# A change to a kernel

A Trainium2 kernel in raw Bass. Each change is traced through the code before it is run; then its result is given, and at the end why.

## The inputs

The reference program's inputs, by name, type and shape:

~~~text
x: float32 [16, 64, 128]
ctx_1024: float32 [16, 64, 128]
mask_BxS2_bk0: bool [16, 64]
L0_attn_x_proj_mu: float32 [128]
L0_attn_xl_w1: float32 [32, 128]
L0_attn_xl_w2: float32 [160, 32]
L0_attn_xl_b2: float32 [160]
L0_attn_x_out_w: float32 [128, 160]
L0_attn_x_bias: float32 [5, 128]
L0_attn_r_w: float32 [64, 128]
L0_attn_w_w1: float32 [64, 128]
L0_attn_w_w2: float32 [64, 64]
L0_attn_w_b: float32 [64]
L0_attn_k_w: float32 [64, 128]
L0_attn_v_w: float32 [128, 128]
L0_attn_g_w: float32 [128, 128]
L0_attn_bonus: float32 [4, 16]
L0_attn_gn_weight: float32 [128]
L0_attn_gn_bias: float32 [128]
L0_attn_o_w: float32 [128, 128]
L0_xattn_W_Q: float32 [128, 128]
L0_xattn_b_Q: float32 [128]
L0_xattn_W_K: float32 [128, 128]
L0_xattn_b_K: float32 [128]
L0_xattn_W_V: float32 [128, 128]
L0_xattn_b_V: float32 [128]
L0_xattn_W_O: float32 [128, 128]
L0_xattn_b_O: float32 [128]
L0_ffn_router_w1: float32 [128, 128]
L0_ffn_router_w2: float32 [128, 16]
L0_ffn_w1: float32 [16, 128, 256]
L0_ffn_w2: float32 [16, 128, 256]
L0_ffn_w3: float32 [16, 256, 128]
~~~

## The kernel

This version passes the check below. Parts that the changes do not touch are left out, as marked.

~~~python
from contextlib import ExitStack
import concourse.bass as bass
from concourse import mybir
F32 = mybir.dt.float32
BF16 = mybir.dt.bfloat16
U8 = mybir.dt.uint8
U32 = mybir.dt.uint32
F32R = mybir.dt.float32r
ALU = mybir.AluOpType
ACT = mybir.ActivationFunctionType
AX_X = mybir.AxisListType.X
P = 128
B, S, D = 16, 64, 128
NPAIR = B // 2
HP = NPAIR // 2
HT = HP * P
NH, DK, DV = 4, 16, 32
XH, XD = 16, 8
R = 32
E, DFF, CAP = 16, 256, 32
EG = 4
EPS = 1e-5
MASKED = -1e30
KRING = 2
WARM0 = 9
WARM = [18, 6, 3]
WRING = 4
ROWS = [0, 1]
GATHER = [(0, 0), (1, 0), (0, 1), (1, 1)]
GBANK = [2, 3, 4, 5]
GACT = [4] * (NPAIR // 2) + [3] * (NPAIR // 2)
AFTER = [dict(oT=6, proj=7, x2T=6, hr=7, lg=6), dict(oT=4, proj=5, x2T=4, hr=5, lg=7)]
TAIL = [dict(o=0, oT=2, proj=3, x1T=2, q=3), dict(o=7, oT=6, proj=7, x1T=6, q=7)]
TURN = [5] * 13 + [0, 1, 2]
LEVELS = [1, 2, 4, 8, 16, 32]
def decoder_kernel(nc, ap, cols, out):
    with ExitStack() as ctx:
        def sb(name, shape, dt=F32):
            return ctx.enter_context(nc.sbuf_tensor(name, shape, dt))
        def sem(name):
            return ctx.enter_context(nc.semaphore(name))
        def sbuf(stack):
            return lambda name, shape, dt=F32: stack.enter_context(nc.sbuf_tensor(name, shape, dt))
        wb = sb("wb", [P, ap["wb"].shape[1]])
        cb = sb("cb", [P, ap["cb"].shape[1]], BF16)
        zeros = sb("zeros", [P, 512], BF16)
        minus_half = sb("minus_half", [P, HP])
        eps = sb("eps", [P, 1])
        res = sb("res", [P, 2, HP, D])
        stats = sb("stats", [P, 2, HP, 6])
        mv = sb("mv", [P, 2, HP, 2])
        veps = sb("veps", [P, 2, HP])
        std = sb("std", [P, 2, HP])
        rstd = sb("rstd", [P, 2, HP])
        x1 = sb("x1", [P, 2, HP, D])
        x2 = sb("x2", [P, 2, HP, D])
        x3 = x1
        ew = sb("ew", [P, WRING, 3, DFF])
        topf = sb("topf", [P, 2, CAP])
        topw = sb("topw", [P, 2, CAP])
        didx = sb("didx", [P, 2, E, CAP], BF16)
        pcol = sb("pcol", [P, 2, 2, 4, 8])
        with ExitStack() as attention:
            sa = sbuf(attention)
            oatt = sa("oatt", [P, NPAIR, XH, XD])
            oT = sa("oT", [P, 2, HT])
            xTn = sa("xTn", [P, 2, HT])
            hr = sa("hr", [P, 2, HT])
            lmax = sa("lmax", [P, 2])
            lexp = sa("lexp", [P, 2, S])
            lsum = sa("lsum", [P, 2])
            lrec = sa("lrec", [P, 2])
            pr = sa("pr", [P, 2, 2, S])
            topv = sa("topv", [P, 2, CAP])
            topi = sa("topi", [P, 2, CAP], U32)
            tsum = sa("tsum", [P, 2])
            dwgt = sa("dwgt", [P, 2, E, CAP])
            w0 = sa("w0", [P, ap["w0"].shape[1]])
            wa = sa("wa", [P, ap["wa"].shape[1]])
# ... lines 80 to 127 left out
        x2l = sb("x2l", [P, 2, HP, D], F32R)
        pick = sb("pick", [P, 2, E * CAP], F32R)
        xh = sb("xh", [P, E, B, CAP], F32R)
        xl = sb("xl", [P, E, B, CAP], F32R)
        wh = sb("wh", [P, 3, 3, DFF], F32R)
        wl = sb("wl", [P, 3, 3, DFF], F32R)
        def const(name):
            pack, rows, at, n = cols[name]
            return {"w0": w0, "wa": wa, "wb": wb, "cb": cb}[pack][0:rows, at:at + n]
        ident = const("ident")
        ps = ctx.enter_context(nc.psum_tensor("ps", [P, 8, 512], F32))
        def bank(hf, i):
            return ps[:, 4 * hf + i, :]
        ld_x, ld_w0, ld_wa, ld_xtm, ld_ctx, ld_wb = [sem(f"ld_x{hf}") for hf in range(2)], sem("ld_w0"), sem("ld_wa"), sem("ld_xtm"), sem("ld_ctx"), sem("ld_wb")
        ld_c, ld_e = sem("ld_c"), [sem(f"ld_e{q}") for q in range(2)]
        stored = sem("stored")
        dve_chain, pool_chain, act_chain = sem("dve_chain"), sem("pool_chain"), sem("act_chain")
        names = """zeros_done zeroed lerp_done low1_mm low1_done mix_mm mixA_done mixB_done x2_mm muls_done
            r_mm k_mm w1_mm wlow_done w2_mm expw_done tot_ready v_mm g_mm v_done gate_t_done gate_done
            kbonus_done kmix_done kdecay_done rx_ready lvl_mm eps_done att_done upd_r upd_k upd_t o_mm gcen_done gsq_done gvar_done
            gstd_done ghalf_done gw_done gb_done gcw_done gout_done oT_mm oT_done proj_mm var_done std_done veps_done rstd_done x1_done x1b_done x1T_mm x1T_done
            kv_mm kc_done vhead_done khead_done const_done q_mm qdiag_done s_mm scen_done smax_done prob_done pT_mm
            pT_done pv_mm oatt_done x2_done x2T_mm x2T_done hr_mm th_done hr_done lg_mm lmax_done lexp_done top_done
            didx_done topw_done dwgt_done row_mm pick_done xg_mm xg_done col_mm pcol_done eq_done place_done
            gate_mm wh_done wl_done hh_done hl_done x2h_done x2l_done y_act xg_act xg_dve up_mm sg_done hid_done y_mm yT_done yTT_mm y_done moe_mm x3_done""".split()
        s = {n: sem(n) for n in names}
        delta_done = [sem(f"delta_done{hf}") for hf in range(2)]
        shifted = [sem(f"shifted{hf}") for hf in range(2)]
        block = ctx.enter_context(nc.Block())
        @block.sync
        def _(sp):
            for hf in range(2):
                sp.dma_start(xT[:, 8 * hf:8 * hf + 8].rearrange("p b s -> p (b s)"), ap["xT"][:, HT * hf:HT * hf + HT]).then_inc(ld_x[hf], 16)
            sp.dma_start(ctxT[:].rearrange("p a b s -> p (a b s)"), ap["ctxT"]).then_inc(ld_ctx, 16)
            sp.dma_start(wb[:], ap["wb"]).then_inc(ld_wb, 16)
            sp.dma_start(cb[:], ap["cb"]).then_inc(ld_c, 16)
            sp.dma_start(key_mask[:], ap["key_mask"]).then_inc(ld_c, 16)
            sp.dma_start(x_tm[:], ap["x"].rearrange("(n a) s d -> (a s) n d", a=2)).then_inc(ld_xtm, 16)
            for k in range(E // 2):
                if 2 * k >= WRING:
                    sp.wait_ge(s["wl_done"], 2 * k - WRING + 2)
                at = 2 * k % WRING
                sp.dma_start(ew[:, at:at + 2].rearrange("p e w f -> p (e w f)"), ap["ew"][:, 2 * k * 3 * DFF:(2 * k + 2) * 3 * DFF]).then_inc(ld_e[k % 2], 16)
            for u in range(4):
                sp.wait_ge(s["x3_done"], 2 * u + 2)
                sp.dma_start(out[4 * u:4 * u + 4].rearrange("(n a) s d -> (a s) n d", a=2),
                             x3[:, u // 2, 2 * (u % 2):2 * (u % 2) + 2]).then_inc(stored, 16)
            sp.wait_ge(stored, 64)
        def token_delta(engine, hf):
            engine.wait_ge(ld_x[hf], 16)
            bs = slice(8 * hf, 8 * hf + 8)
            engine.tensor_tensor(delta[:, bs, 1:S], xT[:, bs, 0:S - 1], xT[:, bs, 1:S], ALU.subtract).then_inc(delta_done[hf], 1)
            engine.tensor_scalar(delta[:, bs, 0:1], xT[:, bs, 0:1], -1.0, None, ALU.mult).then_inc(delta_done[hf], 1)
        @block.tensor
        def _(pe):
            def stay_warm(n, b):
                for _ in range(n):
                    pe.matmul(ps[:, b, :], zeros[:, 0:P], zeros[:], start=True, stop=True)
            pe.wait_ge(s["zeros_done"], 1)
            stay_warm(WARM0, 7)
            pe.wait_ge(ld_w0, 16)
            for hf in range(2):
                pe.wait_ge(s["lerp_done"], hf + 1)
                pe.matmul(bank(hf, 0), const("xl_w1T"), lerp[:, hf, :], start=True, stop=True).then_inc(s["low1_mm"], 1)
            for hf in range(2):
                pe.wait_ge(s["low1_done"], hf + 1)
                pe.matmul(bank(hf, 1), const("xl_w2T")[:, 0:P], low1[:, hf, :], start=True, stop=True).then_inc(s["mix_mm"], 1)
                pe.matmul(bank(hf, 2), const("xl_w2T")[:, P:], low1[:, hf, :], start=True, stop=True).then_inc(s["mix_mm"], 1)
            slot = [0, 3, 1, 2, 0]
            pe.wait_ge(ld_wa, 16)
            for n in range(5):
                for hf in range(2):
# ... lines 200 to 203 left out
                    if n == 4:
                        pe.wait_ge(s["muls_done"], hf + 1)
                    pe.matmul(bank(hf, slot[n]), const("xout")[:, n * D:(n + 1) * D], (mixA if n < 4 else mixB)[:, hf, :],
                              start=True, stop=True).then_inc(s["x2_mm"], 1)
            def split(n, hf, w, b, at):
                src = shiftd[:, hf, n, :].rearrange("p (n a s) -> p a n s", a=2, s=S)
                for par in range(2):
                    mm = pe.matmul(bank(hf, b)[64 * par:64 * par + 64, at:at + HP * S], w, src[:, par],
                                   start=True, stop=True)
                return mm
            for hf in range(2):
                pe.wait_ge(shifted[hf], 1)
                pe.wait_ge(s["muls_done"], 2 + hf + 1)
                split(0, hf, const("r_wT"), 3, 0).then_inc(s["r_mm"], 1)
            for hf in range(2):
                pe.wait_ge(shifted[hf], 2)
                pe.wait_ge(s["muls_done"], 4 + hf + 1)
                pe.matmul(bank(hf, 1)[0:64, :], const("w_w1T"), shiftd[:, hf, 1, :], start=True, stop=True).then_inc(s["w1_mm"], 1)
            for hf in range(2):
                pe.wait_ge(shifted[hf], 3)
                pe.wait_ge(s["rx_ready"], hf + 1)
                split(2, hf, const("k_wT"), 3, HP * S).then_inc(s["k_mm"], 1)
            for hf in range(2):
                pe.wait_ge(s["wlow_done"], hf + 1)
# ... lines 228 to 239 left out
            def gates(hf):
                pe.wait_ge(shifted[hf], 5)
                for n in range(HP):
                    mm = pe.matmul(bank(hf, 0)[:, n * D:(n + 1) * D], shiftd[:, hf, 4, n * P:(n + 1) * P], const("g_wT"),
                                   start=True, stop=True)
                mm.then_inc(s["g_mm"], 1)
            def context_keys(hf):
                if hf == 0:
                    pe.wait_ge(ld_ctx, 16)
                    pe.wait_ge(ld_wb, 16)
                pe.wait_ge(s["expw_done"], hf + 1)
                for g in range(2):
                    for par in range(2):
                        mm = pe.matmul(bank(hf, 1)[64 * par:64 * par + 64, g * 256:(g + 1) * 256], const("W_K")[:, 64 * g:64 * g + 64],
                                       ctxT[:, HP * hf:HP * hf + HP, par, :], start=True, stop=True)
                mm.then_inc(s["kv_mm"], 1)
            def context_values(hf):
                pe.wait_ge(s["gate_done"], hf + 1)
                for b in range(8):
                    for hh in range(2):
                        mm = pe.matmul(bank(hf, 0)[64 * hh:64 * hh + 64, b * 64:b * 64 + 64], ctxT[:, HP * hf + b // 2, b % 2, :],
                                       const("W_V2")[:, hh * 64:hh * 64 + 64], start=True, stop=True)
                mm.then_inc(s["kv_mm"], 1)
# ... lines 263 to 307 left out
            def transposes(b, src, signal, pairs_of=None, before=0):
                for q in range(HP):
                    if pairs_of:
                        pe.wait_ge(s[pairs_of], before + q + 1)
                    mm = pe.transpose(ps[:, b, q * P:(q + 1) * P], src[:, q, :], ident)
                mm.then_inc(s[signal], 1)
            def project(hf, b, w):
                for q in range(HP):
                    mm = pe.matmul(ps[:, b, q * P:(q + 1) * P], oT[:, hf, q * P:(q + 1) * P], w, start=True, stop=True)
                mm.then_inc(s["proj_mm"], 1)
# ... lines 318 to 337 left out
            def scores(i):
                q, g = i // 2, i % 2
                if i % NPAIR < 2:
                    pe.wait_ge(s["qdiag_done"], 2 * (i // NPAIR) + g + 1)
                if g == 0:
                    pe.wait_ge(s["khead_done"], q + 1)
                if i >= 2:
                    pe.wait_ge(s["scen_done"], i - 1)
                pe.matmul(ps[:, i % 2, :], qdiag[:, g, q, :], khead[:, g, q % KRING], start=True, stop=False)
                pe.matmul(ps[:, i % 2, :], const("parsel"), mask_row[:, q, None, :].broadcast_to([2, 8, S]),
                          start=False, stop=True).then_inc(s["s_mm"], 1)
            def weigh(i):
                q, g = i // 2, i % 2
                if i >= 2:
                    pe.wait_ge(s["pT_done"], i - 1)
                pe.wait_ge(s["prob_done"], i + 1)
                for c in range(4):
                    mm = pe.transpose(ps[:, 2 + i % 2, c * P:(c + 1) * P], prob[:, i % 2, c * P:(c + 1) * P], ident)
                mm.then_inc(s["pT_mm"], 1)
            def values(i):
                q, g = i // 2, i % 2
                pe.wait_ge(s["pT_done"], i + 1)
                if q >= 2 and g == 0:
                    pe.wait_ge(s["oatt_done"], q - 1)
                o = ps[:, 4 + q % 2, 0:288].rearrange("p (a c x) -> p a c x", a=2, c=8)
                for c in range(4):
                    mm = pe.matmul(o[:, :, 4 * g + c, :], probT[:, i % 2, c, :],
                                   vhead[:, q, :, 4 * g + c].rearrange("p a h x -> p a (h x)"), start=True, stop=True)
                mm.then_inc(s["pv_mm"], 1)
            def turn_outputs(hf):
                pe.wait_ge(s["oatt_done"], HP * hf + HP)
                transposes(AFTER[hf]["oT"], oatt[:, HP * hf:HP * hf + HP].rearrange("p n h d -> p n (h d)"), "oT_mm")
            def project_outputs(hf):
                pe.wait_ge(s["oT_done"], 2 + hf + 1)
                project(hf, AFTER[hf]["proj"], const("W_O"))
            def turn_x2(hf):
                transposes(AFTER[hf]["x2T"], x2[:, hf], "x2T_mm", "x2_done", HP * hf)
            def router_hidden(hf):
                pe.wait_ge(s["x2T_done"], hf + 1)
                pe.matmul(ps[:, AFTER[hf]["hr"], :], const("router_w1"), xTn[:, hf, :], start=True, stop=True).then_inc(s["hr_mm"], 1)
            def router_logits(hf):
                pe.wait_ge(s["hr_done"], hf + 1)
                for second in range(2):
                    for g in range(4):
                        b = 2 * g + second
                        mm = pe.matmul(ps[2 * E * g:2 * E * g + 2 * E, AFTER[hf]["lg"], 0:S], const("router_w2")[:, (1 - second) * E:(3 - second) * E],
                                       hr[:, hf, b * S:(b + 1) * S], start=(second == 0), stop=(second == 1), skip_group_check=True)
                mm.then_inc(s["lg_mm"], 1)
# ... lines 386 to 410 left out
            def columns(hf):
                pe.wait_ge(s["lexp_done"], hf + 1)
                pe.wait_ge(s["dwgt_done"], hf + 1)
                b = AFTER[hf]["lg"]
                for eg in range(4):
                    pe.matmul(ps[:, b, 128 + eg * 8:136 + eg * 8], didx[:, hf, EG * eg:EG * eg + EG, :].rearrange("p e j -> p (e j)"),
                              const("bsel8b"), start=True, stop=True)
                    mm = pe.matmul(ps[:, b, 192 + eg * 8:200 + eg * 8], dwgt[:, hf, EG * eg:EG * eg + EG, :].rearrange("p e j -> p (e j)"),
                                   const("bsel8"), start=True, stop=True)
                mm.then_inc(s["col_mm"], 1)
            def row(q):
                if q % HP == 0:
                    pe.wait_ge(s["didx_done"], q // HP + 1)
                if q >= 2:
                    pe.wait_ge(s["pick_done"], q - 1)
                pe.matmul(ps[:, ROWS[q % 2], :], const("bsel")[:, (q % HP) * P:(q % HP + 1) * P],
                          didx[:, q // HP].rearrange("p e j -> p (e j)"), start=True, stop=True).then_inc(s["row_mm"], 1)
            def gather(q):
                hf = q // HP
                if q % HP == 0:
                    pe.wait_ge(s["x2l_done"], hf + 1)
                pe.wait_ge(s["pick_done"], q + 1)
                for k, (par, part) in enumerate(GATHER):
                    rows = slice(64 * par, 64 * par + 64)
                    if q >= 1:
                        if k < GACT[q - 1]:
                            pe.wait_ge(s["xg_act"], sum(GACT[:q - 1]) + k + 1)
                        else:
                            pe.wait_ge(s["xg_dve"], q - NPAIR // 2)
                    if k == 0:
                        stay_warm(2, GBANK[0])
                    pe.matmul(ps[:, GBANK[k], :], (x2h, x2l)[part][rows, hf, q % HP, :], pick[rows, q % 2, :],
                              start=True, stop=True).then_inc(s["xg_mm"], 1)
            stay_warm(WARM[1], 2)
            router_logits(1)
# ... lines 446 to 466 left out
            stay_warm(4, ROWS[0])
            pe.wait_ge(s["xg_act"], sum(GACT))
            pe.wait_ge(s["xg_dve"], NPAIR // 2)
            def three(out_ps, w_at, rhs_h, rhs_l, first, last):
                w_h, w_l = wh[:, w_at[0], w_at[1], w_at[2]], wl[:, w_at[0], w_at[1], w_at[2]]
                pe.matmul(out_ps, w_h, rhs_h, start=first, stop=False)
                pe.matmul(out_ps, w_h, rhs_l, start=False, stop=False)
                return pe.matmul(out_ps, w_l, rhs_h, start=False, stop=last)
            def up(e):
                pe.wait_ge(s["wl_done"], e + 1)
                for f in range(2):
                    fs = slice(f * P, (f + 1) * P)
                    r_h, r_l = (x[:, e].rearrange("p b j -> p (b j)") for x in (xh, xl))
                    if e >= 1:
                        pe.wait_ge(s["sg_done"], 2 * (e - 1) + f + 1)
                    three(ps[:, 2 * f, :], (e % 3, 0, fs), r_h, r_l, True, True).then_inc(s["gate_mm"], 1)
                    if e >= 1:
                        pe.wait_ge(s["hid_done"], 2 * (e - 1) + f + 1)
                    three(ps[:, 2 * f + 1, :], (e % 3, 1, fs), r_h, r_l, True, True).then_inc(s["up_mm"], 1)
            def down(e):
                if e >= 1:
                    pe.wait_ge(s["yT_done"], e)
                for f in range(2):
                    pe.wait_ge(s["hl_done"], 2 * e + f + 1)
                    mm = three(ps[:, 4, :], (e % 3, 2, slice(f * P, (f + 1) * P)), hid_h[:, e % 2, f, :], hid_l[:, e % 2, f, :], f == 0, f == 1)
                mm.then_inc(s["y_mm"], 1)
            def turn(k):
                eg, t = k // 4, k % 4
                pe.wait_ge(s["yT_done"], EG * eg + EG)
                if 1 <= k <= 12:
                    pe.wait_ge(s["y_done"], k)
                for b in range(4):
                    mm = pe.transpose(ps[:, TURN[k], b * P:(b + 1) * P],
                                      yT[:, eg % 2, 4 * t + b].rearrange("p e j -> p (e j)"), ident)
                mm.then_inc(s["yTT_mm"], 1)
            def put(k):
                eg, t = k // 4, k % 4
                if k < 12:
                    pe.wait_ge(s["y_done"], k + 1)
                elif k % 2 == 0:
                    pe.wait_ge(s["y_done"], 13 + (k - 12) // 2)
                else:
                    pe.wait_ge(s["y_act"], 1 + (k - 12) // 2)
                if k == 0:
                    pe.wait_ge(s["pcol_done"], 2)
                if k % 2 == 0:
                    pe.wait_ge(s["place_done"], k // 2 + 1)
                for b in range(4):
                    bb = 4 * t + b
                    q, par = bb // 2, bb % 2
                    mm = pe.matmul(ps[64 * par:64 * par + 64, 6 + q // HP, (q % HP) * D:(q % HP + 1) * D], place[:, eg, bb, :], y[:, k % 4, b, :],
                                   start=(eg == 0 and q % HP == 0), stop=(eg == 3), skip_group_check=True)
                mm.then_inc(s["moe_mm"], 1)
            for e in range(E + 1):
                if e < E:
                    up(e)
                if e >= 6:
                    put(e - 6)
                if e >= 5:
                    turn(e - 5)
                if e >= 1:
                    down(e - 1)
                if e == 1:
                    columns(1)
            put(11)
            turn(12)
            turn(13)
            put(12)
            turn(14)
            put(13)
            turn(15)
            put(14)
            put(15)
        @block.gpsimd
        def _(pool):
            done = [0]
            def link(ins):
                done[0] += 1
                ins.then_inc(pool_chain, 1)
                pool.wait_ge(pool_chain, done[0])
            for t in (kbonus, kdecay):
                pool.memset(t[:], 0.0).then_inc(s["zeroed"], 1)
            pool.memset(minus_half[:], -0.5).then_inc(s["eps_done"], 1)
            pool.memset(eps[:], EPS).then_inc(s["eps_done"], 1)
            token_delta(pool, 1)
            xh = xT[:].rearrange("p (f b) s -> p f (b s)", f=2)
            for n in range(5):
                pool.wait_ge(s["muls_done"], 2 * n + 2)
                pool.tensor_tensor(shiftd[:, 1, n, :], shiftd[:, 1, n, :], xh[:, 1, :], ALU.add).then_inc(shifted[1], 1)
            pool.memset(vhead[:], 0.0).then_inc(s["zeroed"], 1)
            pool.wait_ge(s["zeroed"], 3)
            for hh in range(2):
                link(pool.memset(vhead[64 * hh:64 * hh + 64, :, :, :, hh, XD:XD + 1].rearrange("p n a c x -> p (n a c) x"), 1.0))
            pool.wait_ge(s["kdecay_done"], 2)
            for lv in range(5):
                n = LEVELS[lv]
                for hf in range(2):
# ... lines 564 to 571 left out
                    tot = total[lv][:, hf].rearrange("p g (b two) -> p g b two", two=2)
                    pool.tensor_tensor(total[lv + 1][:, hf], tot[:, :, :, 0], tot[:, :, :, 1], ALU.mult).then_inc(s["upd_t"], 1)
                    pool.wait_ge(s["upd_t"], 2 * lv + hf + 1)
                    for par in range(2):
                        rows = slice(64 * par, 64 * par + 64)
                        kd = kdecay[rows, hf, :, 64 * par:64 * par + 64].rearrange("p q (b two n) -> p q b two n", two=2, n=n)[:, :, :, 0, :]
                        tk = tot[rows].rearrange("p (q h) b two -> p q h b two", h=NH)[:, :, 0, :, 1]
                        mm = pool.tensor_tensor(kd, kd, tk[:, :, :, None].broadcast_to([64, HP, S // (2 * n), n]), ALU.mult)
                        if par == 0:
                            link(mm)
# ... lines 582 to 586 left out
            for hf in range(2):
                half_gate = gate_t[:, hf].rearrange("p (q d) -> p q d", d=D)
                pool.wait_ge(s["ghalf_done"], hf + 1)
                pool.tensor_tensor(gate[:, hf].rearrange("p (q d) -> p q d", d=D), half_gate,
                                   const("gnw")[:, None, :].broadcast_to([P, HP, D]), ALU.mult).then_inc(s["gw_done"], 1)
                pool.wait_ge(s["gw_done"], hf + 1)
                pool.tensor_tensor(half_gate, half_gate, const("gnb")[:, None, :].broadcast_to([P, HP, D]), ALU.mult).then_inc(s["gb_done"], 1)
            pool.wait_ge(s["eps_done"], 2)
            def inverse_deviation(k, hf):
                pool.wait_ge(s["veps_done"], 2 * (k - 1) + hf + 1)
                pool.tensor_tensor(rstd[:, hf], veps[:, hf], minus_half[:], ALU.pow).then_inc(s["rstd_done"], 1)
            for hf in range(2):
                pool.wait_ge(s["kc_done"], hf + 1)
# ... lines 600 to 610 left out
            for hf in range(2):
                inverse_deviation(1, hf)
                pool.wait_ge(s["x2h_done"], hf + 1)
                pool.tensor_tensor(x2l[:, hf], x2[:, hf], x2h[:, hf].bitcast(F32), ALU.subtract).then_inc(s["x2l_done"], 1)
            def rest_of_weights(e):
                pool.wait_ge(s["wh_done"], e + 1)
                pool.tensor_tensor(wl[:, e % 3], ew[:, e % WRING], wh[:, e % 3].bitcast(F32), ALU.subtract).then_inc(s["wl_done"], 1)
            for hf in range(2):
                pool.wait_ge(s["topw_done"], hf + 1)
                pool.tensor_tensor(dwgt[:, hf], topw[:, hf, None, :].broadcast_to([P, E, CAP]),
                                   const("hme")[:, :, None].broadcast_to([P, E, CAP]), ALU.mult).then_inc(s["dwgt_done"], 1)
            for e in range(E):
                rest_of_weights(e)
                if 5 <= e < 13:
                    eg, hf = (e - 5) // 2, (e - 5) % 2
                    pool.wait_ge(s["eq_done"], e - 4)
                    pl = place[:, eg, 8 * hf:8 * hf + 8, :]
                    pool.tensor_tensor(pl, pl, pcol[:, hf, 1, eg, :, None].broadcast_to([P, 8, S]), ALU.mult).then_inc(s["place_done"], 1)
            for hf in range(2):
                inverse_deviation(2, hf)
        @block.scalar
        def _(act):
            done = [0]
            def link(ins):
                done[0] += 1
                ins.then_inc(act_chain, 1)
                act.wait_ge(act_chain, done[0])
# ... lines 638 to 643 left out
            for hf in range(2):
                act.wait_ge(s["mix_mm"], 2 * hf + 1)
                act.activation(mixA[:, hf, :], bank(hf, 1), ACT.Tanh, bias=const("xl_b2")).then_inc(s["mixA_done"], 1)
                act.wait_ge(s["mix_mm"], 2 * hf + 2)
                act.activation(mixB[:, hf, :], bank(hf, 2), ACT.Tanh, bias=const("xl_b24")).then_inc(s["mixB_done"], 1)
            act.wait_ge(ld_wa, 16)
            for hf in range(2):
# ... lines 651 to 669 left out
            def decays(hf):
                act.wait_ge(s["w2_mm"], hf + 1)
                act.activation(expw[:, hf, :], bank(hf, 1)[:, 0:HP * S], ACT.Exp, bias=const("w_b")).then_inc(s["expw_done"], 1)
                act.wait_ge(s["expw_done"], hf + 1)
                for h in range(NH):
                    tt = total[0][:, hf].rearrange("p (q h) s -> p q h s", h=NH)[:, :, h, :]
                    mm = act.activation(tt, expw[:, hf, :].rearrange("p (q s) -> p q s", s=S), ACT.Exp, scale=-1.0)
                mm.then_inc(s["tot_ready"], 1)
# ... lines 678 to 687 left out
            for hf in range(2):
                act.wait_ge(s["g_mm"], hf + 1)
                act.activation(gate_t[:, hf, :], bank(hf, 0), ACT.Tanh, scale=0.5).then_inc(s["gate_t_done"], 1)
            for hf in range(2):
                act.wait_ge(s["gate_done"], hf + 1)
                act.activation(gate_t[:, hf, :], gate[:, hf, :], ACT.Copy, scale=0.5).then_inc(s["ghalf_done"], 1)
            act.wait_ge(ld_wb, 16)
            for hf in range(2):
# ... lines 696 to 707 left out
            for hf in range(2):
                act.wait_ge(s["gvar_done"], hf + 1)
                act.activation(gstd[:, hf], gvar[:, hf], ACT.Sqrt, bias=eps[:], scale=1.0 / DV).then_inc(s["gstd_done"], 1)
            def copy_T(dst, hf, b, mm_sem, k, done_sem):
                act.wait_ge(s[mm_sem], k)
                act.activation(dst[:, hf, :], ps[:, b, :], ACT.Copy).then_inc(s[done_sem], 1)
            for hf in range(2):
                copy_T(oT, hf, TAIL[hf]["oT"], "oT_mm", hf + 1, "oT_done")
            def deviation(hf):
                act.wait_ge(s["var_done"], hf + 1)
                act.activation(std[:, hf], mv[:, hf, :, 1], ACT.Sqrt, bias=eps[:]).then_inc(s["std_done"], 1)
            for hf in range(2):
                deviation(hf)
# ... lines 721 to 724 left out
            def queries(hf):
                act.wait_ge(s["q_mm"], hf + 1)
                for g in range(2):
                    for par in range(2):
                        rows = slice(64 * par, 64 * par + 64)
                        mm = act.activation(qdiag[rows, g, HP * hf:HP * hf + HP, 64 * par:64 * par + 64],
                                            ps[rows, TAIL[hf]["q"], 256 * g:256 * g + 256].rearrange("p (q s) -> p q s", s=S),
                                            ACT.Identity, bias=bqs[rows, g:g + 1], scale=XD ** -0.5)
                    mm.then_inc(s["qdiag_done"], 1)
# ... lines 734 to 750 left out
            def router_tanh(hf):
                act.wait_ge(s["hr_mm"], hf + 1)
                act.activation(hr[:, hf, :], ps[:, AFTER[hf]["hr"], :], ACT.Tanh, scale=0.5).then_inc(s["th_done"], 1)
            def round_x2(hf):
                act.wait_ge(s["x2_done"], HP * hf + HP)
                act.activation(x2h[:, hf], x2[:, hf], ACT.Copy).then_inc(s["x2h_done"], 1)
            def router_exp(hf):
                act.wait_ge(s["lmax_done"], hf + 1)
                act.activation(lexp[:, hf, :], ps[:, AFTER[hf]["lg"], 0:S], ACT.Exp, bias=lmax[:, hf:hf + 1], scale=0.5,
                               accum_out=lsum[:, hf:hf + 1]).then_inc(s["lexp_done"], 1)
            def round_weights(e):
                act.wait_ge(ld_e[e // 2 % 2], 16 * (e // 4 + 1))
                if e >= 3:
                    act.wait_ge(s["y_mm"], e - 2)
                act.activation(wh[:, e % 3], ew[:, e % WRING], ACT.Copy).then_inc(s["wh_done"], 1)
            def gathered(q):
                for k in range(GACT[q]):
                    par, part = GATHER[k]
                    act.wait_ge(s["xg_mm"], 4 * q + k + 1)
                    act.activation((xh, xl)[part][:, :, 2 * q + par, :], ps[:, GBANK[k], :].rearrange("p (e j) -> p e j", e=E),
                                   ACT.Copy).then_inc(s["xg_act"], 1)
            copy_T(xTn, 0, AFTER[0]["x2T"], "x2T_mm", 1, "x2T_done")
            router_tanh(0)
# ... lines 774 to 784 left out
            for e in range(E + 1):
                if e < E:
                    for f in range(2):
                        k = 2 * e + f
                        act.wait_ge(s["gate_mm"], k + 1)
                        if k >= 2:
                            act.wait_ge(s["hid_done"], k - 1)
                        act.activation(sg[:, f, :], ps[:, 2 * f, :], ACT.Silu).then_inc(s["sg_done"], 1)
                    for f in range(2):
                        act.wait_ge(s["hid_done"], 2 * e + f + 1)
                        if e >= 2:
                            act.wait_ge(s["y_mm"], e - 1)
                        act.activation(hid_h[:, e % 2, f, :], hid[:, f, :], ACT.Copy).then_inc(s["hh_done"], 1)
                if e >= 1:
                    d = e - 1
                    act.wait_ge(s["y_mm"], d + 1)
                    if d >= 8 and d % 4 == 0:
                        act.wait_ge(s["yTT_mm"], 4 * (d // 4 - 1))
                    act.activation(yT[:, (d // 4) % 2, :, d % 4, :], ps[:, 4, :].rearrange("p (b j) -> p b j", b=B), ACT.Copy).then_inc(s["yT_done"], 1)
                if e + 2 < E:
                    round_weights(e + 2)
            act.wait_ge(s["yTT_mm"], 14)
            act.wait_ge(s["moe_mm"], 10)
            act.activation(y[:, 1].rearrange("p b d -> p (b d)"), ps[:, TURN[13], :], ACT.Copy).then_inc(s["y_act"], 1)
            act.wait_ge(s["yTT_mm"], 16)
            act.wait_ge(s["moe_mm"], 12)
            act.activation(y[:, 3].rearrange("p b d -> p (b d)"), ps[:, TURN[15], :], ACT.Copy).then_inc(s["y_act"], 1)
        @block.vector
        def _(dve):
            done = [0]
            def link(ins):
                done[0] += 1
                ins.then_inc(dve_chain, 1)
                dve.wait_ge(dve_chain, done[0])
            dve.memset(zeros[:], 0.0).then_inc(s["zeros_done"], 1)
            token_delta(dve, 0)
            dve.wait_ge(ld_w0, 16)
            xh = xT[:].rearrange("p (f b) s -> p f (b s)", f=2)
            dh = delta[:].rearrange("p (f b) s -> p f (b s)", f=2)
            for hf in range(2):
                dve.wait_ge(delta_done[hf], 2)
                dve.scalar_tensor_tensor(lerp[:, hf, :], dh[:, hf], const("mu"), xh[:, hf], ALU.mult, ALU.add).then_inc(s["lerp_done"], 1)
            link(dve.memset(attT[:], 0.0))
            dve.wait_ge(ld_c, 32)
            link(dve.tensor_scalar(mask_row[:], key_mask[:], MASKED, None, ALU.mult))
            slot = [0, 3, 1, 2, 0]
            dve.wait_ge(ld_wa, 16)
            for n in range(5):
                for hf in range(2):
                    dve.wait_ge(s["x2_mm"], 2 * n + hf + 1)
                    dve.scalar_tensor_tensor(shiftd[:, hf, n, :], bank(hf, slot[n]), const("x_bias")[:, n:n + 1], dh[:, hf],
                                             ALU.add, ALU.mult).then_inc(s["muls_done"], 1)
                dve.wait_ge(s["muls_done"], 2 * n + 1)
                dve.tensor_tensor(shiftd[:, 0, n, :], shiftd[:, 0, n, :], xh[:, 0], ALU.add).then_inc(shifted[0], 1)
            for hf in range(2):
                dve.wait_ge(s["r_mm"], hf + 1)
                rps = bank(hf, 3)[:, 0:HP * S].rearrange("p (q s) -> p q s", s=S)
                dve.tensor_tensor(rdecay[:, hf].rearrange("p (q h) s -> p q h s", h=NH), rps[:, :, None, :].broadcast_to([P, HP, NH, S]),
                                  const("hm4")[:, None, :, None].broadcast_to([P, HP, NH, S]), ALU.mult).then_inc(s["rx_ready"], 1)
            def gate_of(hf):
                dve.wait_ge(s["gate_t_done"], hf + 1)
                dve.scalar_tensor_tensor(gate[:, hf, :], gate_t[:, hf, :], 1.0, bank(hf, 0), ALU.add, ALU.mult).then_inc(s["gate_done"], 1)
            def context_values(hf):
                if hf == 0:
                    dve.wait_ge(pool_chain, 2)
                dve.wait_ge(s["kv_mm"], 2 + hf + 1)
                for hh in range(2):
                    rows = slice(64 * hh, 64 * hh + 64)
                    dst = vhead[rows, HP * hf:HP * hf + HP, :, :, hh, 0:XD].rearrange("p n a c x -> p (n a) c x")
                    mm = dve.tensor_tensor(dst, bank(hf, 0)[rows].rearrange("p (b c x) -> p b c x", c=8, x=XD),
                                           const("b_V")[rows].rearrange("p (c x) -> p c x", c=8)[:, None].broadcast_to([64, 8, 8, XD]), ALU.add)
                mm.then_inc(s["vhead_done"], 1)
            dve.wait_ge(ld_wb, 16)
            masks = const("masks").bitcast(U32).rearrange("p (l n) -> p l n", l=7)
            for step in range(7):
                n = LEVELS[max(step - 1, 0)]
                for hf in range(2):
# ... lines 862 to 866 left out
                    if 1 <= step <= 5:
                        lv = step - 1
                        if lv == 0:
                            dve.wait_ge(s["tot_ready"], hf + 1)
                            dve.wait_ge(s["rx_ready"], hf + 1)
                        else:
                            dve.wait_ge(s["upd_t"], 2 * (lv - 1) + hf + 1)
                            dve.wait_ge(s["upd_r"], 2 * (lv - 1) + hf + 1)
                        rd = rdecay[:, hf].rearrange("p g (b two n) -> p g b two n", two=2, n=n)[:, :, :, 1, :]
                        tt = total[lv][:, hf].rearrange("p g (b two) -> p g b two", two=2)[:, :, :, 0]
                        dve.tensor_tensor(rd, rd, tt[:, :, :, None].broadcast_to([P, HP * NH, S // (2 * n), n]), ALU.mult).then_inc(s["upd_r"], 1)
                if step == 2:
                    gate_of(0)
# ... lines 880 to 884 left out
            for hf in range(2):
                dve.wait_ge(s["o_mm"], hf + 1)
                o = ps[:, TAIL[hf]["o"]].rearrange("p (g v) -> p g v", v=DV)
                link(dve.reduce_sum(gsum[:, hf], o, AX_X))
                dve.scalar_tensor_tensor(gcen[:, hf], gsum[:, hf, :, None].broadcast_to([P, HP * NH, DV]), -1.0 / DV, o,
                                         ALU.mult, ALU.add).then_inc(s["gcen_done"], 1)
            for hf in range(2):
                dve.wait_ge(s["gsq_done"], hf + 1)
                dve.reduce_sum(gvar[:, hf], gsq[:, hf], AX_X).then_inc(s["gvar_done"], 1)
            for hf in range(2):
                dve.wait_ge(s["gw_done"], hf + 1)
                gc = gcen[:, hf].rearrange("p g v -> p (g v)")
                dve.tensor_tensor(gc, gc, gate[:, hf, :], ALU.mult).then_inc(s["gcw_done"], 1)
            for hf in range(2):
                dve.wait_ge(s["gstd_done"], hf + 1)
                link(dve.reciprocal(grstd[:, hf], gstd[:, hf]))
                dve.wait_ge(s["gcw_done"], hf + 1)
                dve.wait_ge(s["gb_done"], hf + 1)
                link(dve.tensor_tensor(gout[:, hf].rearrange("p q (h v) -> p (q h) v", v=DV), gcen[:, hf],
                                       grstd[:, hf, :, None].broadcast_to([P, HP * NH, DV]), ALU.mult))
                g2 = gout[:, hf].rearrange("p q d -> p (q d)")
                dve.tensor_tensor(g2, g2, gate_t[:, hf, :], ALU.add).then_inc(s["gout_done"], 1)
            def residual(k, hf, b, other):
                link(dve.tensor_tensor(res[:, hf], ps[:, b].rearrange("p (q d) -> p q d", q=HP), other, ALU.add))
                for q in range(HP):
                    mm = dve.bn_stats(stats[:, hf, q, :], res[:, hf, q, :])
                link(mm)
                for q in range(HP):
                    mm = dve.bn_aggr(mv[:, hf, q, :], stats[:, hf, q, :])
                if k == 0:
                    mm.then_inc(s["var_done"], 1)
                    return
                link(mm)
                dve.tensor_scalar(veps[:, hf], mv[:, hf, :, 1], EPS, None, ALU.add).then_inc(s["veps_done"], 1)
            def normalise(k, hf, dst, signal):
                if k == 0:
                    dve.wait_ge(s["std_done"], hf + 1)
                    link(dve.reciprocal(rstd[:, hf], std[:, hf]))
                else:
                    dve.wait_ge(s["rstd_done"], 2 * (k - 1) + hf + 1)
                for q in range(HP):
                    dve.tensor_scalar(dst[:, hf, q, :], res[:, hf, q, :], mv[:, hf, q, 0:1], rstd[:, hf, q:q + 1],
                                      ALU.subtract, ALU.mult).then_inc(s[signal], 1)
            dve.wait_ge(ld_xtm, 16)
            for hf in range(2):
                dve.wait_ge(s["proj_mm"], hf + 1)
                residual(0, hf, TAIL[hf]["proj"], x_tm[:, HP * hf:HP * hf + HP, :])
            for hf in range(2):
                normalise(0, hf, x1, "x1_done")
            def divide(q):
                dve.wait_ge(s["pv_mm"], 2 * q + 2)
                for par in range(2):
                    rows = slice(64 * par, 64 * par + 64)
                    o = ps[rows, 4 + q % 2, 144 * par:144 * par + 144].rearrange("p (h x) -> p h x", x=XD + 1)
                    mm = dve.reciprocal(oden[rows, q % 2], o[:, :, XD])
                link(mm)
                for par in range(2):
                    rows = slice(64 * par, 64 * par + 64)
                    o = ps[rows, 4 + q % 2, 144 * par:144 * par + 144].rearrange("p (h x) -> p h x", x=XD + 1)
                    mm = dve.tensor_tensor(oatt[rows, q], o[:, :, 0:XD], oden[rows, q % 2, :, None].broadcast_to([64, XH, XD]), ALU.mult)
                mm.then_inc(s["oatt_done"], 1)
            def residual_x1(hf):
                dve.wait_ge(s["proj_mm"], 2 + hf + 1)
                dve.wait_ge(s["x1b_done"], hf + 1)
                residual(1, hf, AFTER[hf]["proj"], x1[:, hf])
            for i in range(2 * NPAIR):
                q = i // 2
# ... lines 952 to 955 left out
                if i >= 2:
                    dve.wait_ge(s["prob_done"], i - 1)
                dve.tensor_tensor(scen[:, i % 2], sc, smax[:, i % 2, :, None].broadcast_to([P, 8, S]), ALU.subtract).then_inc(s["scen_done"], 1)
                if i >= 4 and i % 2 == 0:
                    divide(i // 2 - 2)
# ... lines 961 to 964 left out
            def router_gate(hf):
                dve.wait_ge(s["th_done"], hf + 1)
                dve.scalar_tensor_tensor(hr[:, hf, :], hr[:, hf, :], 1.0, ps[:, AFTER[hf]["hr"], :], ALU.add, ALU.mult).then_inc(s["hr_done"], 1)
            def router_max(hf):
                dve.wait_ge(s["lg_mm"], hf + 1)
                link(dve.tensor_reduce(lmax[:, hf:hf + 1], ps[:, AFTER[hf]["lg"], 0:S], AX_X, ALU.max))
                dve.tensor_scalar(lmax[:, hf:hf + 1], lmax[:, hf:hf + 1], -0.5, None, ALU.mult).then_inc(s["lmax_done"], 1)
            def router_softmax(hf):
                dve.wait_ge(s["lexp_done"], hf + 1)
                link(dve.reciprocal(lrec[:, hf:hf + 1], lsum[:, hf:hf + 1]))
                link(dve.tensor_scalar(pr[:, hf, 0], lexp[:, hf, :], lrec[:, hf:hf + 1], None, ALU.mult))
            def best_eight(hf, k):
                k8 = slice(8 * k, 8 * k + 8)
                link(dve.max(topv[:, hf, k8], pr[:, hf, k % 2]))
                link(dve.max_index(topi[:, hf, k8], topv[:, hf, k8], pr[:, hf, k % 2]))
                if k < CAP // 8 - 1:
                    link(dve.match_replace(pr[:, hf, (k + 1) % 2], topv[:, hf, k8], pr[:, hf, k % 2], -1.0))
            def positions(hf):
                link(dve.tensor_copy(topf[:, hf], topi[:, hf]))
                dve.tensor_tensor(didx[:, hf], topf[:, hf, None, :].broadcast_to([P, E, CAP]),
                                  const("hme")[:, :, None].broadcast_to([P, E, CAP]), ALU.mult).then_inc(s["didx_done"], 1)
            def weight_sum(hf):
                return dve.reduce_sum(tsum[:, hf:hf + 1], topv[:, hf], AX_X)
            def weight_sum_guard(hf):
                return dve.tensor_scalar(tsum[:, hf:hf + 1], tsum[:, hf:hf + 1], 1e-9, None, ALU.add)
            def weight_sum_inverse(hf):
                return dve.reciprocal(tsum[:, hf:hf + 1], tsum[:, hf:hf + 1])
            def normalised_weights(hf):
                dve.tensor_scalar(topw[:, hf], topv[:, hf], tsum[:, hf:hf + 1], None, ALU.mult).then_inc(s["topw_done"], 1)
            def columns(hf):
                dve.wait_ge(s["col_mm"], hf + 1)
                dve.tensor_copy(pcol[:, hf].rearrange("p a g b -> p a (g b)"),
                                ps[:, AFTER[hf]["lg"], 128:256].rearrange("p (a x) -> p a x", a=2)[:, :, 0:32]).then_inc(s["pcol_done"], 1)
            def gathered(q):
                par, part = GATHER[3]
                dve.wait_ge(s["xg_mm"], 4 * q + 4)
                dve.tensor_copy((xh, xl)[part][:, :, 2 * q + par, :], ps[:, GBANK[3], :].rearrange("p (e j) -> p e j", e=E)).then_inc(s["xg_dve"], 1)
            def make_pick(q):
                dve.wait_ge(s["row_mm"], q + 1)
                if q >= 2:
                    dve.wait_ge(s["xg_mm"], 4 * (q - 1))
                dve.tensor_scalar(pick[:, q % 2, :], ps[:, ROWS[q % 2], :], const("tcol"), None, ALU.is_equal).then_inc(s["pick_done"], 1)
# ... lines 1007 to 1034 left out
            for step in (weight_sum, weight_sum_guard, weight_sum_inverse):
                link(step(1))
            normalised_weights(1)
            for q in range(4, NPAIR):
# ... lines 1039 to 1041 left out
            def copy_y(k):
                dve.wait_ge(s["yTT_mm"], k + 1)
                if k >= 4:
                    dve.wait_ge(s["moe_mm"], k - 3)
                dve.tensor_copy(y[:, k % 4].rearrange("p b d -> p (b d)"), ps[:, TURN[k], :]).then_inc(s["y_done"], 1)
            for e in range(E):
                for f in range(2):
                    dve.wait_ge(s["sg_done"], 2 * e + f + 1)
                    dve.wait_ge(s["up_mm"], 2 * e + f + 1)
                    if e >= 1:
                        dve.wait_ge(s["hl_done"], 2 * (e - 1) + f + 1)
                    dve.tensor_tensor(hid[:, f, :], sg[:, f, :], ps[:, 2 * f + 1, :], ALU.mult).then_inc(s["hid_done"], 1)
                for f in range(2):
                    dve.wait_ge(s["hh_done"], 2 * e + f + 1)
                    dve.tensor_tensor(hid_l[:, e % 2, f, :], hid[:, f, :], hid_h[:, e % 2, f, :].bitcast(F32), ALU.subtract).then_inc(s["hl_done"], 1)
                if e == 2:
                    for hf in range(2):
                        columns(hf)
                    dve.wait_ge(s["pcol_done"], 2)
                if 3 <= e < 11:
                    eg, hf = (e - 3) // 2, (e - 3) % 2
                    dve.tensor_tensor(place[:, eg, 8 * hf:8 * hf + 8, :], const("trow")[:, None, :].broadcast_to([P, 8, S]),
                                      pcol[:, hf, 0, eg, :, None].broadcast_to([P, 8, S]), ALU.is_equal).then_inc(s["eq_done"], 1)
                if e >= 5:
                    copy_y(e - 5)
            copy_y(11)
            copy_y(12)
            copy_y(14)
            for hf in range(2):
                dve.wait_ge(s["moe_mm"], 12 + 2 * hf + 2)
                residual(2, hf, 6 + hf, x2[:, hf])
            for hf in range(2):
                normalise(2, hf, x3, "x3_done")
def kernel(**inputs):
    import numpy as np
    import concourse.bacc as bacc
    from concourse.bass_utils import run_bass_kernel_spmd
    i = {k.removeprefix("L0_"): np.asarray(v) for k, v in inputs.items()}
    packs = {"w0": [], "wa": [], "wb": [], "cb": []}
    cols = {}
    def put(pack, name, a):
        a = np.asarray(a)
        a = a.reshape(a.shape[0], -1)
        full = np.zeros((P, a.shape[1]), a.dtype)
        full[:a.shape[0]] = a
        cols[name] = (pack, a.shape[0], sum(x.shape[1] for x in packs[pack]), a.shape[1])
        packs[pack].append(full)
    f32 = np.float32
    import ml_dtypes
    bf = ml_dtypes.bfloat16
    part = np.arange(P)
    tok = part % S
    put("w0", "mu", i["attn_x_proj_mu"][:, None])
    padded = lambda a, rows, columns: np.pad(a, ((0, rows - a.shape[0]), (0, columns - a.shape[1])))
    put("w0", "xl_w1T", padded(i["attn_xl_w1"].T, P, P))
    put("w0", "xl_w2T", padded(i["attn_xl_w2"].T, P, 2 * P))
    put("w0", "xl_b2", i["attn_xl_b2"][:P, None])
# ... lines 1099 to 1112 left out
    put("wa", "hm4", (part[:, None] % 64 // DK == np.arange(NH)).astype(f32))
    put("wb", "ident", np.eye(P, dtype=f32))
    put("wb", "o_wT", i["attn_o_w"].T)
    put("wb", "gnw", np.broadcast_to(i["attn_gn_weight"], (P, D)))
# ... lines 1117 to 1122 left out
    put("wb", "b_Q", np.tile(i["xattn_b_Q"].reshape(2, 64), (1, 2)).T)
    put("wb", "b_K", np.tile(i["xattn_b_K"].reshape(2, 64), (1, 2)).T)
# ... lines 1125 to 1161 left out
    ap = {k: nc.dram_tensor("in_" + k, v.shape, mybir.dt.from_np(v.dtype), kind="ExternalInput").ap() for k, v in arrays.items()}
    out = nc.dram_tensor("out_0", (B, S, D), F32, kind="ExternalOutput").ap()
# ... lines 1164 to 1167 left out
~~~

## The check

Each version is built for the chip and then run in the instruction-level simulator with its race detector on. The run must end, and the outputs must be finite and agree with the reference within bounds. A version can fail by a data race, a semaphore race, a deadlock, NaN or inf, wrong values, a read of memory that it has not written, or a refusal by the build. The simulator fills memory that was never written with NaN and refuses most reads of bytes that still belong to an earlier tile.

## Change 1, to the kernel above

~~~diff
--- before.py
+++ after.py
@@ -52,6 +52,7 @@
         veps = sb("veps", [P, 2, HP])
         std = sb("std", [P, 2, HP])
         rstd = sb("rstd", [P, 2, HP])
+        shift = sb("shift", [P, HP])
         x1 = sb("x1", [P, 2, HP, D])
         x2 = sb("x2", [P, 2, HP, D])
         x3 = x1
@@ -149,7 +150,7 @@
             kv_mm kc_done vhead_done khead_done const_done q_mm qdiag_done s_mm scen_done smax_done prob_done pT_mm
             pT_done pv_mm oatt_done x2_done x2T_mm x2T_done hr_mm th_done hr_done lg_mm lmax_done lexp_done top_done
             didx_done topw_done dwgt_done row_mm pick_done xg_mm xg_done col_mm pcol_done eq_done place_done
-            gate_mm wh_done wl_done hh_done hl_done x2h_done x2l_done y_act xg_act xg_dve up_mm sg_done hid_done y_mm yT_done yTT_mm y_done moe_mm x3_done""".split()
+            gate_mm wh_done wl_done hh_done hl_done x2h_done x2l_done y_act xg_act xg_dve up_mm sg_done hid_done y_mm yT_done yTT_mm y_done moe_mm shift_done x3_done x3_act""".split()
         s = {n: sem(n) for n in names}
         delta_done = [sem(f"delta_done{hf}") for hf in range(2)]
         shifted = [sem(f"shifted{hf}") for hf in range(2)]
@@ -169,7 +170,10 @@
                 at = 2 * k % WRING
                 sp.dma_start(ew[:, at:at + 2].rearrange("p e w f -> p (e w f)"), ap["ew"][:, 2 * k * 3 * DFF:(2 * k + 2) * 3 * DFF]).then_inc(ld_e[k % 2], 16)
             for u in range(4):
-                sp.wait_ge(s["x3_done"], 2 * u + 2)
+                if u < 2:
+                    sp.wait_ge(s["x3_act"], 2 * u + 2)
+                else:
+                    sp.wait_ge(s["x3_done"], 2 * (u - 2) + 2)
                 sp.dma_start(out[4 * u:4 * u + 4].rearrange("(n a) s d -> (a s) n d", a=2),
                              x3[:, u // 2, 2 * (u % 2):2 * (u % 2) + 2]).then_inc(stored, 16)
             sp.wait_ge(stored, 64)
@@ -517,9 +521,13 @@
                     mm = pe.matmul(ps[64 * par:64 * par + 64, 6 + q // HP, (q % HP) * D:(q % HP + 1) * D], place[:, eg, bb, :], y[:, k % 4, b, :],
                                    start=(eg == 0 and q % HP == 0), stop=(eg == 3), skip_group_check=True)
                 mm.then_inc(s["moe_mm"], 1)
+            def add_x2(hf):
+                pe.matmul(ps[:, 6 + hf, :], ident, x2[:, hf].rearrange("p q d -> p (q d)"), start=False, stop=False, skip_group_check=True)
             for e in range(E + 1):
                 if e < E:
                     up(e)
+                if e == E:
+                    add_x2(0)
                 if e >= 6:
                     put(e - 6)
                 if e >= 5:
@@ -531,6 +539,7 @@
             put(11)
             turn(12)
             turn(13)
+            add_x2(1)
             put(12)
             turn(14)
             put(13)
@@ -809,6 +818,12 @@
             act.wait_ge(s["yTT_mm"], 16)
             act.wait_ge(s["moe_mm"], 12)
             act.activation(y[:, 3].rearrange("p b d -> p (b d)"), ps[:, TURN[15], :], ACT.Copy).then_inc(s["y_act"], 1)
+            act.wait_ge(s["moe_mm"], 14)
+            act.wait_ge(s["rstd_done"], 3)
+            act.wait_ge(s["shift_done"], 1)
+            for q in range(HP):
+                act.activation(x3[:, 0, q, :], ps[:, 6, q * D:(q + 1) * D], ACT.Identity, bias=shift[:, q:q + 1],
+                               scale=rstd[:, 0, q:q + 1]).then_inc(s["x3_act"], 1)
         @block.vector
         def _(dve):
             done = [0]
@@ -909,6 +924,8 @@
                 for q in range(HP):
                     mm = dve.bn_stats(stats[:, hf, q, :], res[:, hf, q, :])
                 link(mm)
+                variances(k, hf)
+            def variances(k, hf):
                 for q in range(HP):
                     mm = dve.bn_aggr(mv[:, hf, q, :], stats[:, hf, q, :])
                 if k == 0:
@@ -1069,9 +1086,16 @@
             copy_y(14)
             for hf in range(2):
                 dve.wait_ge(s["moe_mm"], 12 + 2 * hf + 2)
-                residual(2, hf, 6 + hf, x2[:, hf])
-            for hf in range(2):
-                normalise(2, hf, x3, "x3_done")
+                for q in range(HP):
+                    mm = dve.bn_stats(stats[:, hf, q, :], ps[:, 6 + hf, q * D:(q + 1) * D])
+                link(mm)
+                variances(2, hf)
+            dve.wait_ge(s["rstd_done"], 3)
+            dve.scalar_tensor_tensor(shift[:], mv[:, 0, :, 0], -1.0, rstd[:, 0], ALU.mult, ALU.mult).then_inc(s["shift_done"], 1)
+            dve.wait_ge(s["rstd_done"], 4)
+            for q in range(HP):
+                dve.tensor_scalar(x3[:, 1, q, :], ps[:, 7, q * D:(q + 1) * D], mv[:, 1, q, 0:1], rstd[:, 1, q:q + 1],
+                                  ALU.subtract, ALU.mult).then_inc(s["x3_done"], 1)
 def kernel(**inputs):
     import numpy as np
     import concourse.bacc as bacc
~~~

### Trace

Step 1. Hunks in order.
- A new buffer `shift` [P, HP] F32, 16 bytes per partition, outside the attention stack.
- Two new semaphores, `shift_done` and `x3_act`.
- Sync: stores u=0,1 wait on `x3_act`, stores u=2,3 on `x3_done`.
- PE: `add_x2(hf)` adds identity times x2 into bank 6+hf, at e == E for hf 0 and before `put(12)` for hf 1.
- ACT: four Identity activations from bank 6 into x3[:, 0].
- DVE: `residual` is split and `variances` holds its tail.
- DVE end: bn_stats read banks 6 and 7 directly, then `shift`, then four tensor_scalar ops from bank 7 into x3[:, 1].

Step 2. Does `add_x2(0)` accumulate or overwrite? `put` uses `start=(eg == 0 and q % HP == 0)`. `put(0)` (e=6) covers bb 0..3, so q=0,1. Both parities of q=0 start, each clearing bank 6 over its own two quadrants. q=1 and `put(1)` (q=2,3) find clear bits and overwrite, setting the bits. `put(2)` (q=4,5) does the same in bank 7, and `put(3)` at e=9 finishes it. At e=16 the order is `up` skipped, `add_x2(0)`, `put(10)`. `put(9)` was issued at e=15, so every column of bank 6 in all four quadrants has its bit set. The Trainium skill's PSUM page states that a matmul without the first flag adds where the bit is set. It adds.

Step 3. Could a later start erase it? A start needs eg == 0, which means k ≤ 3. `put(12)` and `put(13)` have eg=3 and start=False, so they add to bank 6. For bank 7, `add_x2(1)` follows `put(11)`, with bits set since `put(3)`; `put(14)` and `put(15)` add afterwards. TURN banks are 5, 0, 1, 2, the `up` banks 0..3 and the `down` bank 4. None touches 6 or 7.

Step 4. Operands of `add_x2`. `ident` is F32 [128,128] in wb, and `x2[:, hf]` flattens to [128, 512] F32. The output is 512 fp32, one bank. Both operands are in SBUF with one dtype, as in the lerp matmul. ident.T @ x2 = x2, with the layout (q d) matching `(q % HP) * D` columns and token partitions 64*par+s. The old code viewed bank 6+hf as "p (q d)" against x2[:, hf], so the placement agrees. `skip_group_check=True` is given, as in `put`.

Step 5. Is x2 complete when PE reads it? `turn_x2` passes `"x2_done", HP * hf` and waits for each q, reaching 4 and 8 on PE long before e=16. wb was waited for at `ld_wb`. x2 lies outside the attention stack, and the printed tail never writes it (x3 aliases x1). The read is covered.

Step 6. Bank timing against other engines. `columns` on DVE reads banks 6 and 7 at columns 128..255, but `put(0)` waits `pcol_done` 2, before any add. The final DVE read of bank 6 waits `moe_mm` 14, which is `put(13)`; matmuls complete in program order, so `add_x2(0)` is in. Of banks 6 and 7, PE then writes only bank 7 (`put(14)`, `put(15)`). The bank 7 read waits 16, after `add_x2(1)` and `put(15)`. No overlap.

Step 7. Can ACT and DVE read bank 6 together? ACT waits `shift_done` 1. DVE issues that op after `link(mm)` for both halves' bn_stats, so DVE's bank 6 reads have ended. DVE afterwards reads only bank 7, while ACT reads bank 6. These are different banks, so no collision.

Step 8. Python and the chain. `residual` calls `variances(k, hf)`, defined right after it in the same scope and before any call, so the name resolves. For k=0 the `return` after `var_done` leaves only `variances`, and nothing followed it in `residual`. For k=2: four bn_stats, link, four bn_aggr, link, then veps with `veps_done`. The statistics are linked before they are read. bn_stats has a single PSUM tensor input, which VectorE may read.

Step 9. Counts. `veps_done`: k=1 gives 1,2 and k=2 gives 3,4. Pool `inverse_deviation(2, hf)` waits 3 and 4 and raises `rstd_done` to 3 and 4. DVE waits 3 before `shift` and 4 before the bank 7 normalisation; ACT waits 3. Pool's second write is rstd[:, 1], disjoint from rstd[:, 0], which ACT and the shift op read. Pool needs nothing from the new ACT work, so there is no cycle.

Step 10. Does `shift` hold the right value? mv[:, 0, :, 0] is [P,4], times -1.0, times rstd[:, 0] [P,4], giving -mean*rstd. ACT computes scale*in+bias = rstd*x - mean*rstd, the same normalisation as subtract then mult. Bias and scale are [128,1] pointers, legal for ACTIVATE. Identity sits among the functions the tables serve cheaply; `queries` already uses it. The first write of `shift` precedes its read by `shift_done`, and it is written once.

Step 11. Would ACT stall something by waiting? Before `moe_mm` 14 it has issued both `y_act` increments. `put(13)` needs `y_act` 1 and `put(15)` needs 2. `put(14)` needs `y_done` 14, reached by `copy_y(0..12)` and `copy_y(14)`, before DVE's wait. `shift_done` needs `moe_mm` 16, which depends on nothing ACT does later. It ends.

Step 12. ACT now writes x3[:, 0], which is x1. Earlier readers: DVE `residual(1)` lies ahead of `shift_done` in DVE order. The x1 transposes by PE and the `x1b_done` step precede it, the latter waited for in `residual_x1`; some of those lines are left out. ACT's position after the MoE puts it behind all printed ones.

Step 13. Stores. u=0 waits `x3_act` 2 and reads q 0,1; u=1 waits 4. u=2 waits `x3_done` 2 and u=3 waits 4, against four increments by DVE for hf 1. ACT and VectorE are strict FIFO, so counts name the right tiles. `stored` reaches 64.

Step 14. Semaphores: the name list grows from 108 to 110, plus about twenty others, below the 256 on the core, of which some are reserved. The new buffer `shift` is 16 bytes per partition; the full total cannot be formed.

Step 15. Nothing found breaks order, value or legality. The riskiest new access is ACT's read of bank 6 beside DVE's work, closed by `act.wait_ge(s["shift_done"], 1)`; next is the addition into an open accumulation, closed by bits set from `put(0)` to `put(3)`. The forecast is a pass, with a small remainder for left-out lines.

Verdict before the run: it passes the check (chance of passing: 93 in 100).

### Result

The version passed the check.

## Why change 1 passed

A near version failed with a data race:

~~~text
PsumBankConflict: PSUM bank conflict (core 0): DVE READ(ps) and the earlier PE WRITE(ps) both use PSUM bank 6, partitions 0-31, and nothing orders them: the earlier instruction is PE instruction #1019 and engine DVE is only synchronized with PE instructions through #1016.
Prior Instruction I-1519 :  PE Matmult out=[dt.float32@ps_set+3456:[[4096, 64], [1, 128]]] in=[dt.float32@y_set+768:[[2048, 128], [1, 128]], dt.float32@place_set+3456:[[4096, 128], [1, 64]]] start_tensor_calc=False stop_tensor_calc=True tile_size=(128, 64) tile_position=(0, 0) 
[cut]
~~~

From that version to this one (the hunks that bear on the fault; 3 others are left out):

~~~diff
--- before.py
+++ after.py
@@ -1086,17 +1086,15 @@
             copy_y(14)
             for hf in range(2):
+                dve.wait_ge(s["moe_mm"], 12 + 2 * hf + 2)
                 for q in range(HP):
-                    if q % 2 == 0:
-                        dve.wait_ge(s["moe_mm"], 12 + 2 * hf + q // 2 + 1)
                     mm = dve.bn_stats(stats[:, hf, q, :], ps[:, 6 + hf, q * D:(q + 1) * D])
                 link(mm)
                 variances(2, hf)
-            for hf in range(2):
-                dve.wait_ge(s["rstd_done"], 2 + hf + 1)
-                if hf == 1:
-                    dve.scalar_tensor_tensor(shift[:], mv[:, 1, HP // 2:, 0], -1.0, rstd[:, 1, HP // 2:], ALU.mult, ALU.mult).then_inc(s["shift_done"], 1)
-                for q in range((HP, HP // 2)[hf]):
-                    dve.tensor_scalar(x3[:, hf, q, :], ps[:, 6 + hf, q * D:(q + 1) * D], mv[:, hf, q, 0:1], rstd[:, hf, q:q + 1],
-                                      ALU.subtract, ALU.mult).then_inc(s["x3_done"], 1)
+            dve.wait_ge(s["rstd_done"], 3)
+            dve.scalar_tensor_tensor(shift[:], mv[:, 0, :, 0], -1.0, rstd[:, 0], ALU.mult, ALU.mult).then_inc(s["shift_done"], 1)
+            dve.wait_ge(s["rstd_done"], 4)
+            for q in range(HP):
+                dve.tensor_scalar(x3[:, 1, q, :], ps[:, 7, q * D:(q + 1) * D], mv[:, 1, q, 0:1], rstd[:, 1, q:q + 1],
+                                  ALU.subtract, ALU.mult).then_inc(s["x3_done"], 1)
 def kernel(**inputs):
     import numpy as np
~~~

The weakest place is DVE's direct read of the accumulation in bank 6, which is safe only once PE has stopped adding to it. `put(12)` and `put(13)` both write bank 6. This version keeps `dve.wait_ge(s["moe_mm"], 12 + 2 * hf + 2)` ahead of the whole `bn_stats` loop, so for hf 0 the count is 14 and `put(13)` has finished.

The near version waited per pair of q, with `12 + 2 * hf + q // 2 + 1`, which is 13 at hf 0, q 0. That covers only `put(12)`. The message's write at ps+3456 is bank 6, column 384, with y+768 and place+3456: the third matmul of `put(13)` (bb 6, q 3). DVE likely read columns of q 0 or 1. The columns differ, but the bank and partitions 0-31 are shared. The PSUM skill page and the message give the same rule: two engines on one bank and quadrant must be ordered, whatever the columns.

ACT's read of bank 6 follows `shift_done`, raised after DVE's last bank 6 read, and DVE then reads only bank 7. `add_x2` adds rather than overwrites because the bits of both banks were set by `put(0)` to `put(3)`, and it is issued before the `put(13)` and `put(15)` that the waits count.

On a chip. No chip run of this version is shown, and a pass in the simulator leaves that open.

The trace in hindsight. The forecast was right. Step 6 decided it: DVE's read of bank 6 waits for `moe_mm` 14, that is `put(13)`, and matmuls complete in program order; Step 7 adds that ACT and DVE never read that bank together. Recounted: 108 names become 110, `y_done` reaches 14 with `copy_y(14)`, and `put(9)` is issued at e 15. Step 12 rested partly on left-out lines for the earlier readers of x1, and Step 14 could not form the SBUF total; the pass settles both for the simulator and the build.

To carry over. When an engine is made to read a PSUM accumulation directly, check that its wait covers the last matmul into that bank and quadrant, not only the last one into the columns read. When the reads are split between two engines, check that their reads of one bank are ordered too.
